# Shortened end of the kernel: the last expert's weighting moved to the vector engine, the final output tile processed in two halves, and a reordering of scalar-engine work in the normalisation loop

A Trainium2 kernel in raw Bass, reviewed for correctness before it was run.

## The reference

~~~python
import numpy as np
import jax
import jax.numpy as jnp
def _softmax(x, axis=-1):
    return jax.nn.softmax(x, axis=axis)
def _gelu(x):
    return jax.nn.gelu(x, approximate=True)
def _silu(x):
    return jax.nn.silu(x)
def _sigmoid(x):
    return jax.nn.sigmoid(x)
def _layernorm(x, axis=-1, eps=1e-05):
    m = jnp.mean(x, axis=axis, keepdims=True)
    v = jnp.var(x, axis=axis, keepdims=True)
    return (x - m) / jnp.sqrt(v + eps)
def _scatter_add(tgt, idx, src, axis=0):
    return tgt.at[idx].add(src)
def _segment_sum(src, seg, n):
    return jax.ops.segment_sum(src, seg, n)
kernel_name = 'mk_sandwich_d1_jaxref_r8_239193'
def setup_inputs(seed: int=0):
    np.random.seed(seed)
    _w = jnp.asarray
    def _L0_attn_setup():
        import jax, jax.numpy as jnp
        import numpy as np
        B, T, D_MODEL, STATE = (4, 512, 128, 32)
        LN_EPS = 1e-05
        def _layernorm(x, w, b):
            mu = jnp.mean(x, axis=-1, keepdims=True)
            var = jnp.mean(jnp.square(x - mu), axis=-1, keepdims=True)
            return (x - mu) * jax.lax.rsqrt(var + LN_EPS) * w + b
        key = jax.random.key(seed)
        ks = jax.random.split(key, 8)
        x = jax.random.normal(ks[0], (B, T, D_MODEL), dtype=jnp.float32)
        bound_d = 1.0 / np.sqrt(D_MODEL)
        bound_n = 1.0 / np.sqrt(STATE)
        Wa_w = jax.random.normal(ks[1], (STATE, D_MODEL), dtype=jnp.float32) * 0.02
        Wa_b = jnp.zeros((STATE,), dtype=jnp.float32)
        WB_w = jax.random.normal(ks[2], (STATE, D_MODEL), dtype=jnp.float32) * 0.02
        WB_b = jax.random.uniform(ks[3], (STATE,), jnp.float32, -bound_d, bound_d)
        WC_w = jax.random.normal(ks[4], (D_MODEL, STATE), dtype=jnp.float32) * 0.02
        WC_b = jax.random.uniform(ks[5], (D_MODEL,), jnp.float32, -bound_n, bound_n)
        log_gamma = jnp.asarray(0.0, dtype=jnp.float32)
        D_skip = jax.random.normal(ks[6], (D_MODEL,), dtype=jnp.float32) * 0.01
        ln_w = jnp.ones((D_MODEL,), dtype=jnp.float32)
        ln_b = jnp.zeros((D_MODEL,), dtype=jnp.float32)
        return {'x': x, 'Wa_w': Wa_w, 'Wa_b': Wa_b, 'log_gamma': log_gamma, 'WB_w': WB_w, 'WB_b': WB_b, 'WC_w': WC_w, 'WC_b': WC_b, 'D_skip': D_skip, 'ln_w': ln_w, 'ln_b': ln_b}
    _L0_attn_in = _L0_attn_setup()
    def _L0_ffn_setup():
        import jax, jax.numpy as jnp
        import numpy as np
        B, S, D = (1, 256, 128)
        I = 256
        E = 8
        K = 2
        LIMIT = 7.0
        ALPHA = 1.702
        EPS = 1e-05
        def _swiglu(h):
            x_glu = jnp.minimum(h[..., ::2], LIMIT)
            x_lin = jnp.clip(h[..., 1::2], -LIMIT, LIMIT)
            return x_glu * jax.nn.sigmoid(ALPHA * x_glu) * (x_lin + 1.0)
        def _moe(t, gate_w, gate_b, mlp1_w, mlp1_b, mlp2_w, mlp2_b):
            T = t.shape[0]
            logits = t @ gate_w + gate_b
            top_v, top_i = jax.lax.top_k(logits, K)
            probs = jax.nn.softmax(top_v, axis=-1)
            w = jnp.zeros((T, E), t.dtype).at[jnp.arange(T)[:, None], top_i].set(probs)
            def body(acc, ew):
                w1, b1, w2, b2, we = ew
                h = _swiglu(t @ w1 + b1)
                y = h @ w2 + b2
                return (acc + we[:, None] * y, None)
            acc0 = jnp.zeros((T, t.shape[1]), t.dtype)
            acc, _ = jax.lax.scan(body, acc0, (mlp1_w, mlp1_b, mlp2_w, mlp2_b, w.T))
            return acc
        key = jax.random.key(seed)
        ks = jax.random.split(key, 4)
        s = 0.02
        return {'x': jax.random.normal(ks[0], (B, S, D), jnp.float32), 'norm_scale': jnp.ones((D,), jnp.float32), 'gate_w': jax.random.normal(ks[1], (D, E), jnp.float32) * s, 'gate_b': jnp.zeros((E,), jnp.float32), 'mlp1_w': jax.random.normal(ks[2], (E, D, 2 * I), jnp.float32) * s, 'mlp1_b': jnp.zeros((E, 2 * I), jnp.float32), 'mlp2_w': jax.random.normal(ks[3], (E, I, D), jnp.float32) * s, 'mlp2_b': jnp.zeros((E, D), jnp.float32)}
    _L0_ffn_in = _L0_ffn_setup()
    _d = {'L0_attn_x': _L0_attn_in['x'], 'L0_attn_Wa_w': _L0_attn_in['Wa_w'], 'L0_attn_Wa_b': _L0_attn_in['Wa_b'], 'L0_attn_log_gamma': _L0_attn_in['log_gamma'], 'L0_attn_WB_w': _L0_attn_in['WB_w'], 'L0_attn_WB_b': _L0_attn_in['WB_b'], 'L0_attn_WC_w': _L0_attn_in['WC_w'], 'L0_attn_WC_b': _L0_attn_in['WC_b'], 'L0_attn_D_skip': _L0_attn_in['D_skip'], 'L0_attn_ln_w': _L0_attn_in['ln_w'], 'L0_attn_ln_b': _L0_attn_in['ln_b'], 'L0_ffn_norm_scale': _L0_ffn_in['norm_scale'], 'L0_ffn_gate_w': _L0_ffn_in['gate_w'], 'L0_ffn_gate_b': _L0_ffn_in['gate_b'], 'L0_ffn_mlp1_w': _L0_ffn_in['mlp1_w'], 'L0_ffn_mlp1_b': _L0_ffn_in['mlp1_b'], 'L0_ffn_mlp2_w': _L0_ffn_in['mlp2_w'], 'L0_ffn_mlp2_b': _L0_ffn_in['mlp2_b']}
    _x0 = _d['L0_attn_x']
    _d['L0_attn_x'] = jax.random.normal(jax.random.fold_in(jax.random.key(seed), 1), (8, 512, 128), dtype=_x0.dtype)
    del _x0
    return _d
def reference(L0_attn_x, L0_attn_Wa_w, L0_attn_Wa_b, L0_attn_log_gamma, L0_attn_WB_w, L0_attn_WB_b, L0_attn_WC_w, L0_attn_WC_b, L0_attn_D_skip, L0_attn_ln_w, L0_attn_ln_b, L0_ffn_norm_scale, L0_ffn_gate_w, L0_ffn_gate_b, L0_ffn_mlp1_w, L0_ffn_mlp1_b, L0_ffn_mlp2_w, L0_ffn_mlp2_b):
    def _L0_attn_ref(x, Wa_w, Wa_b, log_gamma, WB_w, WB_b, WC_w, WC_b, D_skip, ln_w, ln_b):
        import jax, jax.numpy as jnp
        import numpy as np
        B, T, D_MODEL, STATE = (4, 512, 128, 32)
        LN_EPS = 1e-05
        def _layernorm(x, w, b):
            mu = jnp.mean(x, axis=-1, keepdims=True)
            var = jnp.mean(jnp.square(x - mu), axis=-1, keepdims=True)
            return (x - mu) * jax.lax.rsqrt(var + LN_EPS) * w + b
        residual = x
        xn = _layernorm(x, ln_w, ln_b)
        gamma = jax.nn.sigmoid(log_gamma)
        a = gamma * jnp.tanh(jnp.einsum('btd,nd->btn', xn, Wa_w) + Wa_b)
        a_hat = jnp.fft.fft(a, axis=-1)
        mag = jnp.maximum(jnp.abs(a_hat), 1e-08)
        a_hat = a_hat * jax.nn.sigmoid(2.0 * (1.0 - mag))
        u = jnp.einsum('btd,nd->btn', xn, WB_w) + WB_b
        u_hat = jnp.fft.fft(u, axis=-1)
        def combine(c1, c2):
            a1, b1 = c1
            a2, b2 = c2
            return (a1 * a2, a2 * b1 + b2)
        _, h_hat = jax.lax.associative_scan(combine, (a_hat, u_hat), axis=1)
        h = jnp.real(jnp.fft.ifft(h_hat, axis=-1)).astype(x.dtype)
        y = jnp.einsum('btn,dn->btd', h, WC_w) + WC_b + D_skip * residual
        return y
    def _L0_ffn_ref(x, norm_scale, gate_w, gate_b, mlp1_w, mlp1_b, mlp2_w, mlp2_b):
        import jax, jax.numpy as jnp
        import numpy as np
        B, S, D = (1, 256, 128)
        I = 256
        E = 8
        K = 2
        LIMIT = 7.0
        ALPHA = 1.702
        EPS = 1e-05
        def _swiglu(h):
            x_glu = jnp.minimum(h[..., ::2], LIMIT)
            x_lin = jnp.clip(h[..., 1::2], -LIMIT, LIMIT)
            return x_glu * jax.nn.sigmoid(ALPHA * x_glu) * (x_lin + 1.0)
        def _moe(t, gate_w, gate_b, mlp1_w, mlp1_b, mlp2_w, mlp2_b):
            T = t.shape[0]
            logits = t @ gate_w + gate_b
            top_v, top_i = jax.lax.top_k(logits, K)
            probs = jax.nn.softmax(top_v, axis=-1)
            w = jnp.zeros((T, E), t.dtype).at[jnp.arange(T)[:, None], top_i].set(probs)
            def body(acc, ew):
                w1, b1, w2, b2, we = ew
                h = _swiglu(t @ w1 + b1)
                y = h @ w2 + b2
                return (acc + we[:, None] * y, None)
            acc0 = jnp.zeros((T, t.shape[1]), t.dtype)
            acc, _ = jax.lax.scan(body, acc0, (mlp1_w, mlp1_b, mlp2_w, mlp2_b, w.T))
            return acc
        Bx, Sx, Dx = x.shape
        ms = jnp.mean(x * x, axis=-1, keepdims=True)
        t = (x * jax.lax.rsqrt(ms + EPS) * norm_scale).reshape(Bx * Sx, Dx)
        y = _moe(t, gate_w, gate_b, mlp1_w, mlp1_b, mlp2_w, mlp2_b)
        return x + y.reshape(Bx, Sx, Dx)
    x = L0_attn_x
    x = x + _layernorm(_L0_attn_ref(_layernorm(x, axis=-1), L0_attn_Wa_w, L0_attn_Wa_b, L0_attn_log_gamma, L0_attn_WB_w, L0_attn_WB_b, L0_attn_WC_w, L0_attn_WC_b, L0_attn_D_skip, L0_attn_ln_w, L0_attn_ln_b), axis=-1)
    x = x + _layernorm(_L0_ffn_ref(_layernorm(x, axis=-1), L0_ffn_norm_scale, L0_ffn_gate_w, L0_ffn_gate_b, L0_ffn_mlp1_w, L0_ffn_mlp1_b, L0_ffn_mlp2_w, L0_ffn_mlp2_b), axis=-1)
    return x
_drawn_inputs = setup_inputs
def setup_inputs(seed=0):
    import zlib
    import numpy as np
    out = dict(_drawn_inputs(seed))
    spreads = {'L0_attn_Wa_b': (0.0, 0.1),
     'L0_attn_ln_w': (1.0, 0.2),
     'L0_attn_ln_b': (0.0, 0.305),
     'L0_ffn_norm_scale': (1.0, 0.6),
     'L0_ffn_gate_b': (0.0, 0.347),
     'L0_ffn_mlp1_b': (0.0, 0.8),
     'L0_ffn_mlp2_b': (0.0, 0.269)}
    factors = {'L0_ffn_mlp1_w': 4.833, 'L0_ffn_mlp2_w': 4.487}
    for name, (base, spread) in spreads.items():
        noise = np.random.default_rng([zlib.crc32(name.encode()), seed]).standard_normal(out[name].shape)
        drawn = base * np.exp(spread * noise) if base else spread * noise
        out[name] = jnp.asarray(drawn.astype(out[name].dtype))
    for name, factor in factors.items():
        out[name] = (out[name] * factor).astype(out[name].dtype)
    return out
~~~

## The kernel before

This version passed the check below.

Parts that the change does not touch are left out, as marked.

~~~python
from contextlib import ExitStack
import numpy as np
import concourse.bass as bass
from concourse import mybir
ALU = mybir.AluOpType
ACT = mybir.ActivationFunctionType
AX = mybir.AxisListType
F32 = mybir.dt.float32
F32R = mybir.dt.float32r
I32 = mybir.dt.int32
P = 128
B, T, D = 8, 512, 128
NS = 32
BG = 4
NG = B // BG
TT = T // P
NU = NG * TT
UT = BG * P
NE = 8
HB = 2
L = 8
C1 = T // L
C2 = C1 // L
KB = NS // 2 - 1
EPS = 1e-5
ALPHA = 1.702
LIMIT = 7.0
NBANK = 8
def shape_constants():
# ... lines 30 to 46 left out
    rank = np.tile(NE - np.arange(NE), (P, 1))
    return {"ident": np.eye(P), "dft": dft, "idft": idft, "select": select, "rank": rank}
def build(nc, x, wab, bab, log_gamma, wc4, rows2, cols3, gate_w, gate_b, w1, b1, w2, b2x2,
          ident, dft, idft, select, rank, out):
    with ExitStack() as ctx:
        def sb(name, shape, dt=F32):
            return ctx.enter_context(nc.sbuf_tensor(name, shape, dt))
        def sem(name):
            return ctx.enter_context(nc.semaphore(name))
        bank = ctx.enter_context(nc.psum_tensor("bank", [P, NBANK, 512], F32))
        X = sb("X", [P, NU, BG, D])
        R = sb("R", [P, NU, BG, D])
# ... lines 59 to 90 left out
        NT = NU * BG
        NQ = NT // 2
# ... lines 93 to 99 left out
        Z = sb("Z", [P, 2, BG, D])
# ... lines 101 to 115 left out
        S = part(au, 0, 4, L, C1)
# ... lines 117 to 121 left out
        TE = NT * NE
# ... lines 123 to 133 left out
        O = part(tT, 0, BG, D)
# ... lines 135 to 202 left out
        silu_done = sem("silu_done")
        wb_done = sem("wb_done")
        p_done = sem("p_done")
        hi_done = sem("hi_done")
        lo0_done = sem("lo0_done")
        lo1_done = sem("lo1_done")
        pw_done = sem("pw_done")
        y2_done = sem("y2_done")
        yT_done = sem("yT_done")
        tr_done = sem("tr_done")
        clip_done = sem("clip_done")
        o_done = sem("o_done")
        o_bn = sem("o_bn")
        o_stats = sem("o_stats")
        o_pow = sem("o_pow")
        o_neg = sem("o_neg")
        o_scale = sem("o_scale")
        on_done = sem("on_done")
        fin_done = sem("fin_done")
        fin_free = sem("fin_free")
        out_done = sem("out_done")
        block = ctx.enter_context(nc.Block())
        NFIRST, NSMALL = 5, 9
        def zT_bank(n):
            return bank[:, n % 2, :]
        A_BANK, U_BANK, AHAT, UHAT, HT_BANK = 2, 3, 6, 2, 0
        Y_BANKS, LOGITS = 4, 2
        Y2, WB, TR = 4, 5, 7
        def tile_of(b, j):
            return (b // BG) * TT + j, b % BG
        out_v = out.rearrange("(g i) (j p) d -> p g j i d", g=NG, p=P)
        @block.sync
        def _(sp):
            for b in range(B):
                g, i = divmod(b, BG)
                sp.dma_start(X[:, g * TT:(g + 1) * TT, i, :],
                             x[b].rearrange("(j p) d -> p j d", p=P)).then_inc(x_in[b], 16)
            rest = [(rows_s[:], rows2.rearrange("(o r) d -> o r d", o=1).to_broadcast([P, 2, D])),
                    (sel_s, select), (b1_s[:], b1), (b2_s[:], b2x2),
                    (idft_s[:], idft), (wc4_s[:], wc4), (gate_ws[:], gate_w),
                    (gate_bs[:], gate_b.to_broadcast([P, NE])), (rank_s[:], rank)]
            assert len(rest) == NSMALL
            sp.dma_start(dft_s[:], dft).then_inc(dft_in, 16)
            sp.dma_start(w2_st, w2).then_inc(w2_in, 16)
            for dst, src in rest:
                sp.dma_start(dst, src).then_inc(small_in, 16)
            for n in range(0, NE, 4):
                sp.dma_start(w1_st[:, n:n + 4, :], w1[:, n:n + 4, :]).then_inc(w1_in, 16)
            sp.sem_inc(fin_free)
            for u in range(NU):
                sp.wait_ge(fin_done, u + 1)
                sp.dma_start(out_v[:, u // TT, u % TT, :, :], fin[:]).then_inc(out_done, 16)
                sp.wait_ge(out_done, 16 * (u + 1))
                if u < NU - 1:
                    sp.sem_inc(fin_free)
        @block.gpsimd
        def _(pool):
            chain = [0]
            def link(ins):
                chain[0] += 1
                ins.then_inc(pool_chain, 1)
                pool.wait_ge(pool_chain, chain[0])
            def loose(ins):
                chain[0] += 1
                ins.then_inc(pool_chain, 1)
            pool.memset(half[:], -0.5).then_inc(half_set, 1)
            pool.wait_ge(half_set, 1)
            pool.memset(wab_s[:], 0.0).then_inc(wab_zero, 1)
            pool.wait_ge(wab_zero, 1)
            def scales(which, n, counted, done):
                v, m = nrm[:, which, n, :, :], mv[:, which, n, :, :]
                k = 1 if which == 1 else 2
                if which == 0:
                    pool.wait_ge(counted, 3 * (n + 1))
                else:
                    pool.wait_ge(counted, BG * (n + 1))
# ... lines 279 to 283 left out
                link(pool.tensor_tensor(v[:, 2:2 + k, :], v[:, 0:k, :],
                                        half[:].rearrange("p (a b) -> p a b", a=2)[:, 0:k, :], ALU.pow))
                pool.tensor_tensor(v[:, 5, :], v[:, 4, :], v[:, 2, :], ALU.mult).then_inc(done, 1)
            def skip_term(u):
                r = R[:, u, :, :]
                pool.wait_ge(r0_done, BG * (u + 1))
                link(pool.tensor_tensor(r, r, rows_s[:, 0:1, :].to_broadcast([P, BG, D]), ALU.mult))
                pool.tensor_tensor(r, r, rows_s[:, 1:2, :].to_broadcast([P, BG, D]),
                                   ALU.add).then_inc(skip_done, 1)
            def weight_rest(n, rounded, hi, lo, source, done):
                pool.wait_ge(rounded, n + 1)
                pool.tensor_tensor(lo[:, n, :], source[:, n, :], hi[:, n, :].bitcast(F32),
                                   ALU.subtract).then_inc(done, 1)
            for b in range(B):
                scales(0, b, x_stats, x_scales)
# ... lines 299 to 302 left out
                if b == 3:
                    pool.wait_ge(gam_sig, 1)
                    pool.wait_ge(dft_in, 16)
                    pool.tensor_scalar(dftg[:], dft_s[:], gam[:, 1:2], None, ALU.mult).then_inc(gam_scaled, 1)
            for n in range(NE):
                weight_rest(n, w2_round, w2_hi, w2_lo, w2_st, w2_split)
            pool.wait_ge(small_in, 16 * NSMALL)
            pool.tensor_scalar(b1_s[:, :, 1, :], b1_s[:, :, 1, :], 1.0, None, ALU.add).then_inc(setup, 1)
            pool.wait_ge(b2_round, 1)
            pool.tensor_tensor(b2_lo[:], b2_s[:], b2_hi[:].bitcast(F32), ALU.subtract).then_inc(b2_split, 1)
            for n in range(NE):
                weight_rest(n, w1_round, w1_hi, w1_lo, w1_st, w1_split)
# ... lines 315 to 318 left out
            for n in range(NU + 2):
                if n < NU:
                    scales(1, n, y_stats, y_scales)
                if n >= 2:
                    scales(2, n - 2, x1_stats, x1_scales)
            def weigh(s, e, reused):
                pool.wait_ge(p_done, s + 1)
                pool.wait_ge(wb_done, s + 1)
                if reused:
                    pool.wait_ge(lo0_done, s - 1)
                    pool.wait_ge(lo1_done, s - 1)
                for h in range(HB):
                    pool.tensor_tensor(pw[e % 2][:, h, :], prod[:, e % 2, h, :], wb[e % 2][:, 0, :],
                                       ALU.mult).then_inc(pw_done, 1)
            def low_half(s, e):
                pool.wait_ge(hi_done, s * 2 + 1)
                pool.tensor_tensor(pw_lo[:, e % 2, 0, :], pw[e % 2][:, 0, :],
                                   pw_hi[:, e % 2, 0, :].bitcast(F32), ALU.subtract).then_inc(lo0_done, 1)
            def out_scale(v):
                pool.wait_ge(o_stats, v + 1)
                w = nrm[:, 0, 0, :, :]
                pool.tensor_tensor(w[:, 2, :], w[:, 0, :], half[:, 0:BG], ALU.pow).then_inc(o_pow, 1)
                pool.wait_ge(o_pow, v + 1)
                pool.tensor_tensor(w[:, 5, :], w[:, 4, :], w[:, 2, :], ALU.mult).then_inc(o_scale, 1)
            def group(u, first):
                for e in range(NE):
                    s = u * NE + e
                    weigh(s, e, not (first and e < 2))
                    low_half(s, e)
                    if not first and e == 4:
                        out_scale(u - 1)
            group(0, True)
            with pool.Fori(1, NU) as u:
                group(u, False)
            out_scale(NU - 1)
        @block.scalar
        def _(act):
            first = [(ident_s[:], ident), (cols_s[:], cols3), (wab_in, wab), (bab_s[:], bab),
                     (gam[:, 0:1], log_gamma.to_broadcast([P, 1]))]
            assert len(first) == NFIRST
            for dst, src in first:
                act.dma_start(dst, src).then_inc(first_in, 16)
            def normal_x(u):
                g, j = divmod(u, TT)
                act.wait_ge(w1_split, u + 1)
                for i in range(BG):
                    b = g * BG + i
                    act.activation(R[:, u, i, :], X[:, u, i, :], ACT.Identity,
                                   bias=nrm[:, 0, b, 5, j:j + 1],
                                   scale=nrm[:, 0, b, 2, j:j + 1]).then_inc(r0_done, 1)
            def round_weights(n, hi, source, rounded):
                act.activation(hi[:, n, :], source[:, n, :], ACT.Identity).then_inc(rounded, 1)
            def turn_x(b):
                act.wait_ge(zT_done, b + 1)
                if b >= 2:
                    act.wait_ge(proj_done, b - 1)
                act.activation(xnT[:, b % 2, :], zT_bank(b), ACT.Identity, bias=cols_s[:, 1:2],
                               scale=cols_s[:, 0:1]).then_inc(xn_done, 1)
            act.wait_ge(first_in, 16 * NFIRST)
            act.activation(gam[:, 1:2], gam[:, 0:1], ACT.Sigmoid).then_inc(gam_sig, 1)
            for b in range(B + 1):
                if b >= 1:
                    turn_x(b - 1)
                if b in (BG + 1, B):
                    g = 0 if b == BG + 1 else 1
                    act.wait_ge(proj_done, BG * (g + 1))
                    act.activation(au[:, 0, g, :], bank[:, A_BANK + 2 * g, :], ACT.Tanh,
                                   bias=bab_s[:, 0:1]).then_inc(a_done, 1)
                    act.activation(au[:, 1, g, :], bank[:, U_BANK + 2 * g, :], ACT.Identity,
                                   bias=bab_s[:, 1:2]).then_inc(u_done, 1)
                if B - 3 <= b < B:
                    act.wait_ge(w2_in, 16)
                    for n in range(3 * (b - B + 3), min(3 * (b - B + 3) + 3, NE)):
                        round_weights(n, w2_hi, w2_st, w2_round)
                if b == B - 1:
                    act.wait_ge(small_in, 16 * NSMALL)
                    act.activation(b2_hi[:], b2_s, ACT.Identity).then_inc(b2_round, 1)
            act.activation(gam[:, 0:1], half[:, 0:1], ACT.Sqrt, scale=-1.0).then_inc(mag_done, 1)
            act.wait_ge(ahat_done, 1)
            act.activation(sq[:], bank[:, AHAT:AHAT + 2, :], ACT.Square).then_inc(sq_done, 1)
# ... lines 399 to 401 left out
            act.wait_ge(mag_done, 2)
            act.activation(gt[:], gt[:], ACT.Sigmoid, bias=2.0, scale=-2.0).then_inc(gate_done, 1)
            act.wait_ge(uhat_done, 1)
            act.wait_ge(w2_split, NE)
            act.activation(ucol[:], bank[:, UHAT:UHAT + 2, :].rearrange("p r (c l) -> p r l c", l=L),
                           ACT.Identity).then_inc(ucol_done, 1)
            act.wait_ge(guard_done, 2)
            act.activation(areal[:], areal[:], ACT.Sigmoid, bias=2.0, scale=-2.0).then_inc(areal_done, 1)
            act.activation(ureal[:], bank[0:B, UHAT:UHAT + 2, :], ACT.Identity).then_inc(areal_done, 1)
            act.wait_ge(small_in, 16 * NSMALL)
            act.activation(sel_r[:], sel_s, ACT.Identity).then_inc(setup, 1)
            act.wait_ge(w1_in, 32)
            for n in range(NE):
                round_weights(n, w1_hi, w1_st, w1_round)
                if n >= 2:
                    normal_x(n - 2)
            for n in range(NE - 2, NE):
                normal_x(n)
            for g in range(NG):
                act.wait_ge(ih_done, g + 1)
                act.activation(hT[:, g, :].rearrange("p (c l) -> p l c", l=L),
                               bank[:, HT_BANK + g, :].rearrange("p (l c) -> p l c", l=L),
                               ACT.Identity).then_inc(hT_done, 1)
            def route_probs(q):
                tl = slice(q * NQ, (q + 1) * NQ)
                act.wait_ge(gap_done, 2 * (q + 1))
                act.activation(m12[:, 4:6, tl], m12[:, 2:4, tl], ACT.Sigmoid).then_inc(prob_done, 1)
            for n in range(NU + 3):
                if n == NU + 2:
                    route_probs(0)
                if n < NU:
                    act.wait_ge(y_scales, n + 1)
                    for i in range(BG):
                        act.activation(R[:, n, i, :], bank[:, Y_BANKS + n % 4, i * D:(i + 1) * D],
                                       ACT.Identity, bias=nrm[:, 1, n, 5, i:i + 1],
                                       scale=nrm[:, 1, n, 2, i:i + 1]).then_inc(yn_done, 1)
                if 2 <= n < NU + 2:
                    m = n - 2
                    act.wait_ge(x1_scales, m + 1)
                    for i in range(BG):
                        act.activation(R[:, m, i, :], X[:, m, i, :], ACT.Identity,
                                       bias=nrm[:, 2, m, 5, i:i + 1],
                                       scale=nrm[:, 2, m, 2, i:i + 1]).then_inc(r1_done, 1)
                if 3 <= n < NU + 3:
                    m = n - 3
                    act.wait_ge(tTr_done, m + 1)
                    if m >= 2:
                        act.wait_ge(tT_split, m - 1)
                        act.wait_ge(logit_done, m - 1)
                    act.activation(tT[:, m % 2, :], zT_bank(m), ACT.Identity,
                                   scale=cols_s[:, 2:3]).then_inc(tT_done, 1)
                    act.activation(tT_hi[:, m * UT:(m + 1) * UT], zT_bank(m), ACT.Identity,
                                   scale=cols_s[:, 2:3]).then_inc(tT_done, 1)
            def weights_in(n):
                act.wait_ge(wTr_done, n + 1)
                act.activation(wT[:, n * UT:(n + 1) * UT], bank[0:2 * NE, TR, :],
                               ACT.Identity).then_inc(wT_done, 1)
            weights_in(0)
            def linear_half(s, e, h, first):
                k = s * 2 + h
                act.wait_ge(gl_ready, k + 1)
                if h == 0 and not (first and e < 2):
                    act.wait_ge(p_done, s - 1)
                act.activation(lin[:, e % 2, h, :], bank[:, 2 * h + 1, :], ACT.Identity,
                               bias=b1_s[:, e, 1, h:h + 1]).then_inc(l_done, 1)
            def high_half(s, e, h, reused):
                act.wait_ge(pw_done, s * 2 + h + 1)
                if reused and h == 0:
                    act.wait_ge(y2_done, s - 1)
                act.activation(pw_hi[:, e % 2, h, :], pw[e % 2][:, h, :], ACT.Identity).then_inc(hi_done, 1)
            def evacuate_y(v):
                act.wait_ge(y2_done, (v + 1) * NE)
                act.activation(yT[:], bank[:, Y2, :], ACT.Identity).then_inc(yT_done, 1)
            def out_norm(v, tiles):
                act.wait_ge(o_scale, v + 1)
                for i in tiles:
                    act.activation(O[:, i, :], O[:, i, :], ACT.Identity, bias=nrm[:, 0, 0, 5, i:i + 1],
                                   scale=nrm[:, 0, 0, 2, i:i + 1]).then_inc(on_done, 1)
            def group(u, first):
                for e in range(NE):
                    s = u * NE + e
                    act.wait_ge(w_ready, s + 1)
                    if not (first and e < 2):
                        act.wait_ge(pw_done, s * 2 - 2)
                    act.activation(wb[e % 2][:, 0, :], bank[:, WB + e % 2, :], ACT.Copy,
                                   scale=1.0 / ALPHA).then_inc(wb_done, 1)
                    if e == 3 and not first:
                        evacuate_y(u - 1)
                    linear_half(s, e, 0, first)
                    if not (first and e < 2):
                        high_half(s - 2, (e - 2) % NE, 1, not (first and e < 4))
                    if not first and e == 7:
                        out_norm(u - 1, (2, 3))
                    linear_half(s, e, 1, first)
                    if first and e == 0:
                        route_probs(1)
                    act.wait_ge(g_done, s * 2 + 2)
                    act.activation(gact[:, e % 2, :, :], gact[:, e % 2, :, :], ACT.Silu,
                                   scale=ALPHA).then_inc(silu_done, 1)
                    if not (first and e == 0):
                        high_half(s - 1, (e - 1) % NE, 0, not (first and e < 3))
                    if first and e < NU - 1:
                        weights_in(e + 1)
                    if not first and e == 6:
                        out_norm(u - 1, (0, 1))
            group(0, True)
            with act.Fori(1, NU) as u:
                group(u, False)
            high_half(NU * NE - 2, NE - 2, 1, True)
            high_half(NU * NE - 1, NE - 1, 0, True)
            high_half(NU * NE - 1, NE - 1, 1, True)
            evacuate_y(NU - 1)
            out_norm(NU - 1, range(BG))
        @block.vector
        def _(dve):
            chain = [0]
            def link(ins):
                chain[0] += 1
                ins.then_inc(dve_chain, 1)
                dve.wait_ge(dve_chain, chain[0])
            def loose(ins):
                chain[0] += 1
                ins.then_inc(dve_chain, 1)
                return chain[0]
            def stats(tiles, which, n, done):
                part_st = (st_y if which == 1 else st)[:, n % 2, :, :]
                if n >= 2:
                    dve.wait_ge(done, (3 if which == 0 else BG) * (n - 1))
                last = [loose(dve.bn_stats(part_st[:, k, :], tl)) for k, tl in enumerate(tiles)]
                for k in range(BG):
                    dve.wait_ge(dve_chain, last[k])
                    ins = dve.bn_aggr(mv[:, which, n, k, :], part_st[:, k, :])
                    if which == 0:
                        end = loose(ins)
                    else:
                        ins.then_inc(done, 1)
                if which == 0:
                    dve.wait_ge(dve_chain, end)
                    v, m = nrm[:, 0, n, :, :], mv[:, 0, n, :, :]
                    for ins in (dve.tensor_scalar(v[:, 0, :], m[:, :, 1], EPS, None, ALU.add),
                                dve.tensor_scalar(v[:, 1, :], m[:, :, 1], 1.0 + EPS, EPS * EPS,
                                                  ALU.mult, ALU.add),
                                dve.tensor_scalar(v[:, 4, :], m[:, :, 0], -1.0, None, ALU.mult)):
                        ins.then_inc(done, 1)
            def scaled(dst, src, which, n, k, col, done):
                dve.tensor_scalar(dst, src, mv[:, which, n, k, 0:1], nrm[:, which, n, col, k:k + 1],
                                  ALU.subtract, ALU.mult).then_inc(done, 1)
            for b in range(B + 1):
                if b < B:
# ... lines 551 to 559 left out
            dve.wait_ge(sq_done, 1)
            dve.tensor_tensor(gt[:], sq[:, 0, :], sq[:, 1, :], ALU.add).then_inc(mag2_done, 1)
            dve.wait_ge(mag2_done, 1)
            dve.tensor_scalar(gt[:], gt[:], 1e-16, None, ALU.max).then_inc(guard_done, 1)
            dve.wait_ge(abs_done, 1)
            dve.tensor_scalar(areal[:], areal[:], 1e-8, None, ALU.max).then_inc(guard_done, 1)
            dve.wait_ge(gate_done, 1)
            dve.wait_ge(w2_split, NE)
# ... lines 568 to 574 left out
            def real_bins():
                dve.wait_ge(areal_done, 2)
                dve.tensor_tensor(areal[:], bank[0:B, AHAT:AHAT + 2, :], areal[:],
                                  ALU.mult).then_inc(ahat_read, 1)
                dve.wait_ge(ahat_read, 1)
                for r in range(2):
# ... lines 581 to 693 left out
            def route_weights(q):
# ... lines 695 to 701 left out
                dve.tensor_tensor(whl[:, tl, NE:2 * NE], wtok[:, tl, :], whi[:, tl, :].bitcast(F32),
                                  ALU.subtract).then_inc(whl_done, 1)
            for n in range(NU + 4):
                for lag, stage in ((0, y_stat), (1, x1_add), (2, x1_stat), (3, t_norm), (4, t_split)):
# ... lines 706 to 719 left out
            def glu_half(s, e, h, reused):
                if reused and h == 0:
                    dve.wait_ge(p_done, s - 1)
                dve.wait_ge(gl_ready, s * 2 + h + 1)
                dve.tensor_scalar(gact[:, e % 2, h, :], bank[:, 2 * h, :], b1_s[:, e, 0, h:h + 1],
                                  LIMIT, ALU.add, ALU.min).then_inc(g_done, 1)
            def clip(s, e):
                dve.wait_ge(l_done, s * 2 + 2)
                dve.tensor_scalar(lin[:, e % 2, :, :], lin[:, e % 2, :, :], LIMIT + 1.0, 1.0 - LIMIT,
                                  ALU.min, ALU.max).then_inc(clip_done, 1)
            def combine(s, e, reused):
                dve.wait_ge(clip_done, s + 1)
                dve.wait_ge(silu_done, s + 1)
                if reused:
                    dve.wait_ge(pw_done, s * 2 - 2)
                dve.tensor_tensor(prod[:, e % 2, :, :], lin[:, e % 2, :, :], gact[:, e % 2, :, :],
                                  ALU.mult).then_inc(p_done, 1)
            def low_half(s, e):
                dve.wait_ge(hi_done, s * 2 + 2)
                dve.tensor_tensor(pw_lo[:, e % 2, 1, :], pw[e % 2][:, 1, :],
                                  pw_hi[:, e % 2, 1, :].bitcast(F32), ALU.subtract).then_inc(lo1_done, 1)
            def out_in(v):
                dve.wait_ge(tr_done, v + 1)
                dve.tensor_tensor(O[:], bank[:, TR, :].rearrange("p (i d) -> p i d", d=D),
                                  R[:, bass.ds(v, 1), :, :].rearrange("p a i d -> p (a i) d"),
                                  ALU.add).then_inc(o_done, 1)
                dve.wait_ge(o_done, v + 1)
                for i in range(BG):
                    dve.bn_stats(st[:, 0, i, :], O[:, i, :]).then_inc(o_bn, 1)
            def out_aggregate(v):
                for i in range(BG):
                    dve.bn_aggr(mv[:, 0, 0, i, :], st[:, 0, i, :]).then_inc(o_bn, 1)
                dve.wait_ge(o_bn, (v + 1) * 2 * BG)
                dve.tensor_scalar(nrm[:, 0, 0, 4, :], mv[:, 0, 0, :, 0], -1.0, None,
                                  ALU.mult).then_inc(o_neg, 1)
                dve.tensor_scalar(nrm[:, 0, 0, 0, :], mv[:, 0, 0, :, 1], EPS, None,
                                  ALU.add).then_inc(o_stats, 1)
            def out_add(v):
                dve.wait_ge(on_done, BG * (v + 1))
                dve.wait_ge(fin_free, v + 1)
                dve.tensor_tensor(fin[:], O[:], X[:, bass.ds(v, 1), :, :].rearrange("p a i d -> p (a i) d"),
                                  ALU.add).then_inc(fin_done, 1)
            def group(u, first):
                for e in range(NE):
                    s = u * NE + e
                    if not first and e == 5:
                        dve.wait_ge(o_bn, (u - 1) * 2 * BG + BG)
                    if not (first and e == 0):
                        clip(s - 1, (e - 1) % NE)
                    glu_half(s, e, 0, not (first and e < 2))
                    if not (first and e == 0):
                        combine(s - 1, (e - 1) % NE, not (first and e < 3))
                    glu_half(s, e, 1, True)
                    if first and e == 1:
                        route_weights(1)
                    if not (first and e < 2):
                        low_half(s - 2, (e - 2) % NE)
                    if not first and e == 4:
                        out_in(u - 1)
                    if not first and e == 5:
                        out_aggregate(u - 1)
                    if not first and e == 7:
                        out_add(u - 1)
            group(0, True)
            with dve.Fori(1, NU) as u:
                group(u, False)
            clip(NU * NE - 1, NE - 1)
            combine(NU * NE - 1, NE - 1, True)
            low_half(NU * NE - 2, NE - 2)
            low_half(NU * NE - 1, NE - 1)
            out_in(NU - 1)
            dve.wait_ge(o_bn, (NU - 1) * 2 * BG + BG)
            out_aggregate(NU - 1)
            out_add(NU - 1)
        @block.tensor
        def _(pe):
            pe.wait_ge(first_in, 16 * NFIRST)
            def turn_four(dst, src, done):
                for i in range(BG):
                    last = pe.transpose(dst[:, i * P:(i + 1) * P], src(i), ident_s[:])
                last.then_inc(done, 1)
            def transform(g):
                for done, to, table, k in ((a_done, AHAT, dftg, 0), (u_done, UHAT, dft_s, 1)):
                    pe.wait_ge(done, g + 1)
                    for r in range(2):
                        last = pe.matmul(bank[:, to + r, :], table[:, r, g, :], au[:, k, g, :],
                                         start=(g == 0), stop=(g == NG - 1))
                    if g == NG - 1:
                        last.then_inc((ahat_done, uhat_done)[k], 1)
            for b in range(B + 1):
                if b < B:
                    pe.wait_ge(z_done, TT * (b + 1))
                    if b >= 2:
                        pe.wait_ge(xn_done, b - 1)
                    turn_four(zT_bank(b), lambda i: Z[:, b % 2, i, :], zT_done)
                if b >= 1:
# ... lines 816 to 819 left out
                    for r in range(2):
                        last = pe.matmul(bank[:, A_BANK + 2 * g + r, :], wab_s[:, r, i, :],
                                         xnT[:, (b - 1) % 2, :], start=(i == 0), stop=(i == BG - 1))
                    last.then_inc(proj_done, 1)
            pe.wait_ge(dft_in, 16)
            pe.wait_ge(gam_scaled, 1)
# ... lines 826 to 838 left out
            for g in range(NG):
                for r in range(2):
                    last = pe.matmul(bank[:, HT_BANK + g, :], idft_s[:, r, g, :],
                                     S[:, r, :, :].rearrange("p l c -> p (l c)"),
                                     start=(r == 0), stop=(r == 1))
                last.then_inc(ih_done, 1)
            def project(n):
                g, j = divmod(n, TT)
                pe.wait_ge(hT_done, g + 1)
                pe.matmul(bank[:, Y_BANKS + n % 4, :], hT[:, g, j * P:(j + 1) * P], wc4_s[:],
                          start=False, stop=True).then_inc(y_done, 1)
            def turn_t(n):
                pe.wait_ge(t_done, BG * (n + 1))
                pe.wait_ge(hT_done, NG)
                if n >= 2:
                    pe.wait_ge(tT_done, 2 * (n - 1))
                turn_four(zT_bank(n), lambda i: Z[:, n % 2, i, :], tTr_done)
            def logits(n):
                pe.wait_ge(tT_done, 2 * n + 1)
                pe.wait_ge(hT_done, NG)
                for i in range(BG):
                    q, t = divmod(n * BG + i, NQ)
                    last = pe.matmul(bank[:, LOGITS + q, t * NE:(t + 1) * NE], tT[:, n % 2, i * P:(i + 1) * P],
                                     gate_ws[:], start=True, stop=True)
                last.then_inc(logit_done, 1)
            for n in range(4):
                project(n)
# ... lines 866 to 873 left out
            def turn_weights(n):
                pe.wait_ge(whl_done, 2 * (n // TT + 1))
                if n >= 1:
                    pe.wait_ge(wT_done, n)
                for i in range(BG):
                    last = pe.transpose(bank[0:2 * NE, TR, i * P:(i + 1) * P],
                                        whl[:, n * BG + i, :], ident_s[:])
                last.then_inc(wTr_done, 1)
            turn_weights(0)
            def weights_out(u, e):
                pe.matmul(bank[:, WB + e % 2, :], sel_r[:, e, :], wT[:, bass.ds(u * UT, UT)],
                          start=True, stop=True).then_inc(w_ready, 1)
            def mlp1_half(u, s, e, h, first):
                k = s * 2 + h
                if first and e == 0 and h == 1:
                    pe.wait_ge(logit_read, 2)
                if not (first and e == 0):
                    pe.wait_ge(g_done, k - 1)
                    pe.wait_ge(l_done, k - 1)
                hi, lo = tT_hi[:, bass.ds(u * UT, UT)], tT_lo[:, bass.ds(u * UT, UT)]
                for r in range(2):
# ... lines 895 to 899 left out
                    last = pe.matmul(dst, wlo_, hi, start=False, stop=True)
                last.then_inc(gl_ready, 1)
            def mlp2(u, s, e, first):
                if e == 0 and not first:
                    pe.wait_ge(yT_done, u)
                pe.wait_ge(lo0_done, s + 1)
                pe.wait_ge(lo1_done, s + 1)
                y = bank[:, Y2, :]
                for h in range(HB):
# ... lines 909 to 913 left out
                if e == 0:
                    for part in (b2_hi, b2_lo):
                        last = pe.matmul(bank[:, Y2, :], part[:], wT[:, bass.ds(u * UT, UT)],
                                         start=False, stop=False)
                last.then_inc(y2_done, 1)
            def turn_y(v):
                pe.wait_ge(yT_done, v + 1)
                turn_four(bank[:, TR, :], lambda i: yT[:, i * P:(i + 1) * P], tr_done)
            def group(u, first):
                for e in range(NE):
                    s = u * NE + e
                    if not (first and e < 2):
                        pe.wait_ge(wb_done, s - 1)
                    mlp1_half(u, s, e, 0, first)
                    weights_out(u, e)
                    mlp1_half(u, s, e, 1, first)
                    if e >= 3:
                        mlp2(u, s - 3, e - 3, first)
                    elif not first:
                        mlp2(u - 1, s - 3, e + NE - 3, False)
                    if e == 3 and not first:
                        turn_y(u - 1)
                    if first and e < NU - 1:
                        turn_weights(e + 1)
            pe.wait_ge(setup, 2)
            pe.wait_ge(b2_split, 1)
            pe.wait_ge(w1_split, NE)
            pe.wait_ge(w2_split, NE)
            pe.wait_ge(tT_done, 2 * NU)
            pe.wait_ge(tT_split, 1)
            pe.wait_ge(wT_done, 1)
            group(0, True)
            pe.wait_ge(tT_split, NU)
            with pe.Fori(1, NU) as u:
                group(u, False)
            mlp2(NU - 1, NU * NE - 3, NE - 3, False)
            mlp2(NU - 1, NU * NE - 2, NE - 2, False)
            mlp2(NU - 1, NU * NE - 1, NE - 1, False)
            turn_y(NU - 1)
def kernel(**inputs):
    import concourse.bacc as bacc
    from concourse.bass_utils import run_bass_kernel_spmd
    a = {k.split("_", 2)[2]: np.asarray(v) for k, v in inputs.items()}
    f = a["x"].dtype
    wc4 = np.zeros((P, BG * D), f)
    for i in range(BG):
        wc4[i * NS:(i + 1) * NS, i * D:(i + 1) * D] = a["WC_w"].T
    arrays = {
        "x": a["x"],
        "wab": np.stack([a["Wa_w"].T, a["WB_w"].T], 1),
        "bab": np.stack([np.tile(a["Wa_b"], BG), np.tile(a["WB_b"], BG)], 1),
        "log_gamma": a["log_gamma"].reshape(1, 1),
        "wc4": wc4,
        "rows2": np.stack([a["D_skip"], a["WC_b"]]),
        "cols3": np.stack([a["ln_w"], a["ln_b"], a["norm_scale"]], 1),
        "gate_w": a["gate_w"],
        "gate_b": a["gate_b"].reshape(1, NE),
        "w1": a["mlp1_w"].reshape(NE, D, HB * P, 2).transpose(1, 0, 3, 2).reshape(P, NE, 2 * HB * P),
        "b1": a["mlp1_b"].reshape(NE, HB, P, 2).transpose(2, 0, 3, 1),
        "w2": a["mlp2_w"].reshape(NE, HB, P, D).transpose(2, 0, 1, 3).reshape(P, NE, HB * D),
# ... lines 974 to 980 left out
    for name in order:
        arr = np.ascontiguousarray(arrays[name])
        feeds[f"in_{name}"] = arr
        args.append(nc.dram_tensor(f"in_{name}", arr.shape, mybir.dt.from_np(arr.dtype),
                                   kind="ExternalInput").ap())
    args.append(nc.dram_tensor("out_0", (B, T, D), F32, kind="ExternalOutput").ap())
# ... lines 987 to 990 left out
~~~

## The change

The change shortens the serial tail after the last expert. The final product weighting and low-part subtraction move from GpSimd to VectorE. The last MLP2 accumulates its high parts before the low parts arrive. The closing transpose, layer norm, residual add and store run in two halves of two tiles each, so that PE, ACT, DVE, Pool and the store overlap. In the normalisation loop the scalar engine now evacuates the transposed activations before it rewrites the residual.

~~~diff
--- before.py
+++ after.py
@@ -220,8 +220,18 @@
         on_done = sem("on_done")
         fin_done = sem("fin_done")
         fin_free = sem("fin_free")
         out_done = sem("out_done")
+        last_yT = sem("last_yT")
+        last_tr = sem("last_tr")
+        last_o = sem("last_o")
+        last_bn = sem("last_bn")
+        last_aggr = sem("last_aggr")
+        last_stats = sem("last_stats")
+        last_pow = sem("last_pow")
+        last_scale = sem("last_scale")
+        last_norm = sem("last_norm")
+        last_fin = sem("last_fin")
         block = ctx.enter_context(nc.Block())
         NFIRST, NSMALL = 5, 9
         def zT_bank(n):
             return bank[:, n % 2, :]
@@ -229,8 +239,11 @@
         Y_BANKS, LOGITS = 4, 2
         Y2, WB, TR = 4, 5, 7
         def tile_of(b, j):
             return (b // BG) * TT + j, b % BG
+        HT2 = BG // 2
+        def half_of(q):
+            return slice(q * HT2, (q + 1) * HT2)
         out_v = out.rearrange("(g i) (j p) d -> p g j i d", g=NG, p=P)
         @block.sync
         def _(sp):
             for b in range(B):
@@ -248,14 +261,18 @@
                 sp.dma_start(dst, src).then_inc(small_in, 16)
             for n in range(0, NE, 4):
                 sp.dma_start(w1_st[:, n:n + 4, :], w1[:, n:n + 4, :]).then_inc(w1_in, 16)
             sp.sem_inc(fin_free)
-            for u in range(NU):
+            for u in range(NU - 1):
                 sp.wait_ge(fin_done, u + 1)
                 sp.dma_start(out_v[:, u // TT, u % TT, :, :], fin[:]).then_inc(out_done, 16)
                 sp.wait_ge(out_done, 16 * (u + 1))
-                if u < NU - 1:
-                    sp.sem_inc(fin_free)
+                sp.sem_inc(fin_free)
+            for q in range(2):
+                sp.wait_ge(last_fin, q + 1)
+                sp.dma_start(out_v[:, NG - 1, TT - 1, half_of(q), :],
+                             fin[:, half_of(q), :]).then_inc(out_done, 16)
+            sp.wait_ge(out_done, 16 * (NU + 1))
         @block.gpsimd
         def _(pool):
             chain = [0]
             def link(ins):
@@ -339,19 +356,26 @@
                 w = nrm[:, 0, 0, :, :]
                 pool.tensor_tensor(w[:, 2, :], w[:, 0, :], half[:, 0:BG], ALU.pow).then_inc(o_pow, 1)
                 pool.wait_ge(o_pow, v + 1)
                 pool.tensor_tensor(w[:, 5, :], w[:, 4, :], w[:, 2, :], ALU.mult).then_inc(o_scale, 1)
-            def group(u, first):
+            def group(u, first, last):
                 for e in range(NE):
                     s = u * NE + e
-                    weigh(s, e, not (first and e < 2))
-                    low_half(s, e)
+                    if not (last and e == NE - 1):
+                        weigh(s, e, not (first and e < 2))
+                        low_half(s, e)
                     if not first and e == 4:
                         out_scale(u - 1)
-            group(0, True)
-            with pool.Fori(1, NU) as u:
-                group(u, False)
-            out_scale(NU - 1)
+            group(0, True, False)
+            with pool.Fori(1, NU - 1) as u:
+                group(u, False, False)
+            group(NU - 1, False, True)
+            for q in range(2):
+                pool.wait_ge(last_stats, 2 * (q + 1))
+                w = nrm[:, 0, 1 + q, :, 0:HT2]
+                pool.tensor_tensor(w[:, 2, :], w[:, 0, :], half[:, 0:HT2], ALU.pow).then_inc(last_pow, 1)
+                pool.wait_ge(last_pow, q + 1)
+                pool.tensor_tensor(w[:, 5, :], w[:, 4, :], w[:, 2, :], ALU.mult).then_inc(last_scale, 1)
         @block.scalar
         def _(act):
             first = [(ident_s[:], ident), (cols_s[:], cols3), (wab_in, wab), (bab_s[:], bab),
                      (gam[:, 0:1], log_gamma.to_broadcast([P, 1]))]
@@ -434,15 +458,8 @@
                     for i in range(BG):
                         act.activation(R[:, n, i, :], bank[:, Y_BANKS + n % 4, i * D:(i + 1) * D],
                                        ACT.Identity, bias=nrm[:, 1, n, 5, i:i + 1],
                                        scale=nrm[:, 1, n, 2, i:i + 1]).then_inc(yn_done, 1)
-                if 2 <= n < NU + 2:
-                    m = n - 2
-                    act.wait_ge(x1_scales, m + 1)
-                    for i in range(BG):
-                        act.activation(R[:, m, i, :], X[:, m, i, :], ACT.Identity,
-                                       bias=nrm[:, 2, m, 5, i:i + 1],
-                                       scale=nrm[:, 2, m, 2, i:i + 1]).then_inc(r1_done, 1)
                 if 3 <= n < NU + 3:
                     m = n - 3
                     act.wait_ge(tTr_done, m + 1)
                     if m >= 2:
@@ -451,8 +468,15 @@
                     act.activation(tT[:, m % 2, :], zT_bank(m), ACT.Identity,
                                    scale=cols_s[:, 2:3]).then_inc(tT_done, 1)
                     act.activation(tT_hi[:, m * UT:(m + 1) * UT], zT_bank(m), ACT.Identity,
                                    scale=cols_s[:, 2:3]).then_inc(tT_done, 1)
+                if 3 <= n < NU + 3:
+                    m = n - 3
+                    act.wait_ge(x1_scales, m + 1)
+                    for i in range(BG):
+                        act.activation(R[:, m, i, :], X[:, m, i, :], ACT.Identity,
+                                       bias=nrm[:, 2, m, 5, i:i + 1],
+                                       scale=nrm[:, 2, m, 2, i:i + 1]).then_inc(r1_done, 1)
             def weights_in(n):
                 act.wait_ge(wTr_done, n + 1)
                 act.activation(wT[:, n * UT:(n + 1) * UT], bank[0:2 * NE, TR, :],
                                ACT.Identity).then_inc(wT_done, 1)
@@ -509,10 +533,17 @@
                 group(u, False)
             high_half(NU * NE - 2, NE - 2, 1, True)
             high_half(NU * NE - 1, NE - 1, 0, True)
             high_half(NU * NE - 1, NE - 1, 1, True)
-            evacuate_y(NU - 1)
-            out_norm(NU - 1, range(BG))
+            act.wait_ge(y2_done, NU * NE)
+            for q in range(2):
+                cols = slice(q * HT2 * P, (q + 1) * HT2 * P)
+                act.activation(yT[:, cols], bank[:, Y2, cols], ACT.Identity).then_inc(last_yT, 1)
+            for q in range(2):
+                act.wait_ge(last_scale, q + 1)
+                act.activation(O[:, q * HT2, :], O[:, q * HT2, :], ACT.Identity,
+                               bias=nrm[:, 0, 1 + q, 5, 0:1],
+                               scale=nrm[:, 0, 1 + q, 2, 0:1]).then_inc(last_norm, 1)
         @block.vector
         def _(dve):
             chain = [0]
             def link(ins):
@@ -784,14 +815,44 @@
             with dve.Fori(1, NU) as u:
                 group(u, False)
             clip(NU * NE - 1, NE - 1)
             combine(NU * NE - 1, NE - 1, True)
+            dve.wait_ge(wb_done, NU * NE)
+            dve.wait_ge(p_done, NU * NE)
+            dve.wait_ge(pw_done, HB * (NU * NE - 1))
+            dve.wait_ge(lo0_done, NU * NE - 2)
+            e = (NE - 1) % 2
+            for h in range(HB):
+                dve.tensor_tensor(pw[e][:, h, :], prod[:, e, h, :], wb[e][:, 0, :], ALU.mult).then_inc(pw_done, 1)
             low_half(NU * NE - 2, NE - 2)
+            dve.wait_ge(hi_done, HB * NU * NE - 1)
+            dve.wait_ge(lo0_done, NU * NE - 1)
+            dve.tensor_tensor(pw_lo[:, e, 0, :], pw[e][:, 0, :], pw_hi[:, e, 0, :].bitcast(F32),
+                              ALU.subtract).then_inc(lo0_done, 1)
             low_half(NU * NE - 1, NE - 1)
-            out_in(NU - 1)
-            dve.wait_ge(o_bn, (NU - 1) * 2 * BG + BG)
-            out_aggregate(NU - 1)
-            out_add(NU - 1)
+            for q in range(2):
+                dve.wait_ge(last_tr, q + 1)
+                dve.tensor_tensor(O[:, half_of(q), :],
+                                  bank[:, q, 0:HT2 * P].rearrange("p (i d) -> p i d", d=D),
+                                  R[:, NU - 1, half_of(q), :], ALU.add).then_inc(last_o, 1)
+                dve.wait_ge(last_o, q + 1)
+                for i in range(HT2):
+                    dve.bn_stats(st[:, 1, q * HT2 + i, :], O[:, q * HT2 + i, :]).then_inc(last_bn, 1)
+                for i in range(HT2):
+                    dve.wait_ge(last_bn, q * HT2 + i + 1)
+                    dve.bn_aggr(mv[:, 0, 1 + q, i, :], st[:, 1, q * HT2 + i, :]).then_inc(last_aggr, 1)
+                dve.wait_ge(last_aggr, (q + 1) * HT2)
+                w, m = nrm[:, 0, 1 + q, :, 0:HT2], mv[:, 0, 1 + q, 0:HT2, :]
+                dve.tensor_scalar(w[:, 0, :], m[:, :, 1], EPS, None, ALU.add).then_inc(last_stats, 1)
+                dve.tensor_scalar(w[:, 4, :], m[:, :, 0], -1.0, None, ALU.mult).then_inc(last_stats, 1)
+            dve.wait_ge(fin_free, NU)
+            for q in range(2):
+                dve.wait_ge(last_scale, q + 1)
+                k = q * HT2 + 1
+                scaled(O[:, k, :], O[:, k, :], 0, 1 + q, 1, 2, last_norm)
+                dve.wait_ge(last_norm, 2 * (q + 1))
+                dve.tensor_tensor(fin[:, half_of(q), :], O[:, half_of(q), :], X[:, NU - 1, half_of(q), :],
+                                  ALU.add).then_inc(last_fin, 1)
         @block.tensor
         def _(pe):
             pe.wait_ge(first_in, 16 * NFIRST)
             def turn_four(dst, src, done):
@@ -947,10 +1008,27 @@
             with pe.Fori(1, NU) as u:
                 group(u, False)
             mlp2(NU - 1, NU * NE - 3, NE - 3, False)
             mlp2(NU - 1, NU * NE - 2, NE - 2, False)
-            mlp2(NU - 1, NU * NE - 1, NE - 1, False)
-            turn_y(NU - 1)
+            pe.wait_ge(hi_done, HB * NU * NE)
+            e = NE - 1
+            for h in range(HB):
+                for w in (w2_hi, w2_lo):
+                    pe.matmul(bank[:, Y2, :], w[:, e, h * D:(h + 1) * D], pw_hi[:, e % 2, h, :],
+                              start=False, stop=False)
+            for h, done in ((0, lo0_done), (1, lo1_done)):
+                pe.wait_ge(done, NU * NE)
+                last = pe.matmul(bank[:, Y2, :], w2_hi[:, e, h * D:(h + 1) * D], pw_lo[:, e % 2, h, :],
+                                 start=False, stop=(h == HB - 1))
+            last.then_inc(y2_done, 1)
+            pe.wait_ge(g_done, HB * NU * NE)
+            pe.wait_ge(l_done, HB * NU * NE)
+            for q in range(2):
+                pe.wait_ge(last_yT, q + 1)
+                for i in range(HT2):
+                    k = q * HT2 + i
+                    last = pe.transpose(bank[:, q, i * P:(i + 1) * P], yT[:, k * P:(k + 1) * P], ident_s[:])
+                last.then_inc(last_tr, 1)
 def kernel(**inputs):
     import concourse.bacc as bacc
     from concourse.bass_utils import run_bass_kernel_spmd
     a = {k.split("_", 2)[2]: np.asarray(v) for k, v in inputs.items()}
~~~

## The check

The check is the build for the chip, then a run in the instruction-level simulator with its race detector on. The run must end, and the outputs must be finite and agree with the reference within bounds. The ways it can end:

A. it passes
B. a data race: two accesses to the same memory (SBUF, PSUM or DRAM) that nothing orders, a PSUM bank conflict among them
C. a semaphore race: a wait that different increments can meet, or an increment or clear that is not ordered with a wait and can change what the wait sees
D. deadlock or hang: instructions wait on each other for ever, whether the build finds the cycle, the simulator stops, or the run times out
E. NaN or inf turns up in an output or on the way
F. wrong values: finite, but they differ from the reference by more than the check allows
G. a read of memory that was never written or still holds another tile's data, or an access out of bounds
H. the build refuses the kernel: no space, an operand or instruction that the hardware rules do not allow, or a check of the builder such as low-precision accumulation
I. the chip stops the program with an error

## The review, before the run

Constants: NU = 8, NE = 8, BG = 4, HB = 2, HT2 = 2. The last step is s = 63.

**Semaphores that gained a second producer.**
- `pw_done`: Pool now stops after s = 62, at 126. DVE executes `dve.wait_ge(pw_done, HB * (NU * NE - 1))`, which is 126, before adding 127 and 128. The order is fixed.
- `lo0_done`: Pool reaches 63. DVE waits for 63 before its own increment to 64. The order is fixed.
- `last_norm`: ACT increments it once per half, and DVE increments it once per half through `scaled(..., last_norm)`. DVE then executes `dve.wait_ge(last_norm, 2 * (q + 1))`. This needs working out.

Call ACT's increments A0 and A1, and DVE's D0 and D1. DVE issues D0 and then waits for 2, meaning A0 plus D0.

ACT issues A1 after `act.wait_ge(last_scale, 2)`. Pool posts that value after `last_stats` reaches 4. DVE posted both halves' `last_stats` in the earlier loop, before it issued D0. So nothing orders A1 after D0, or after DVE's wait for 2.

A0 plus A1 therefore also make 2 while D0 is still in flight. The following add reads `O[:, half_of(0), :]`, including `O[:, 1, :]`, which D0 writes. The Trainium skill's VectorE page says back-to-back DVE instructions do not make a read after a write safe without a semaphore. That wait is the only protection here, and it does not name D0.

The likely timing is benign, since A1 queues behind A0. The ordering is still not guaranteed. The q = 1 wait for 4 needs all four increments and is sound.

**DVE's takeover of s = 63.**
- `prod` is covered by `p_done` 64 and `wb[1]` by `wb_done` 64.
- Overwriting `pw[1]` needs the s = 61 readers finished. `lo0_done` 62 covers Pool. DVE's own `low_half(61)` precedes `combine(63)`, whose `p_done` is awaited. ACT's reads are covered by `hi_done` 124.
- `pw_lo[:, 1, 0]` was last read by mlp2(61). `hi_done` 127 implies ACT saw `y2_done` 62.
- No cycle appears. ACT's `high_half(62, 1)` needs only 126, from Pool. `high_half(63, 0)` needs 127 and `y2_done` 62, and PE reaches that from earlier low halves.

**PE tail.**
- `hi_done` 128, `lo0_done` 64 and `lo1_done` 64 precede the matching matmuls. The six products use `start=False` on the open Y2 group, and `y2_done` reaches 64.
- Transposes go to banks 0 and 1, the old MLP1 banks. `g_done` 128 and `l_done` 128 show both readers finished. DVE reads bank 0 while PE writes bank 1, so no bank is shared.
- `yT` halves are disjoint columns. `y2_done` 64 follows `turn_y(6)` in PE order, so the overwrite is safe.

**Statistics.** `last_o`, `last_bn`, `last_aggr`, `last_stats`, `last_pow` and `last_scale` each have one producer, and the counts match. `nrm[:, 0, 1 + q]`, `mv[:, 0, 1 + q]` and `st[:, 1]` are retired first-phase slots. Local indices 0 and 1 match tiles `q * HT2` and `q * HT2 + 1`. Subtract-then-multiply on DVE equals ACT's scale and bias.

**Store.** `fin_free` is 1 + 7 = 8 and DVE waits for 8. `out_done` is 112 + 32 = 144 = 16 × 9. The two final stores share the semaphore, but only the total is awaited, and they read disjoint halves of `fin`.

**Normalisation reorder.** R is still rewritten after `x1_scales`, for m = 0..7. The formula `1.0 + EPS, EPS * EPS` suggests that t is computed from X directly, so transposition need not wait on `r1_done`. The hidden `t_norm` leaves a small deadlock risk.

**Build.** Ten more semaphores and ordinary operand shapes look safe.

The least trusted place is the first `last_norm` wait. A detector should report the ambiguous wait itself. It could instead report the read of `O` as a data race.

A 0.10, B 0.11, C 0.72, D 0.03, E 0.01, F 0.01, G 0.01, H 0.01, I 0.00

Forecast: C.

## The result

The version failed with a semaphore race.

~~~text
SemaphoreRace: Activation (I-1202) increments semaphore 203:last_norm from 3 to 4 and is not ordered after DVE (I-2385)'s wait for it >= 2, which can be met by DVE (I-2383) (incremented it to 2) and also by this update: on hardware the wait may pass after either.
~~~

## The repair

A later version passed the same check. Against the failing version:

~~~diff
--- before.py
+++ after.py
@@ -223,19 +223,20 @@
         out_done = sem("out_done")
         last_yT = sem("last_yT")
         last_tr = sem("last_tr")
         last_o = sem("last_o")
         last_bn = sem("last_bn")
         last_aggr = sem("last_aggr")
         last_stats = sem("last_stats")
         last_pow = sem("last_pow")
         last_scale = sem("last_scale")
-        last_norm = sem("last_norm")
+        last_norm0 = sem("last_norm0")
+        last_norm1 = sem("last_norm1")
         last_fin = sem("last_fin")
         block = ctx.enter_context(nc.Block())
         NFIRST, NSMALL = 5, 9
         def zT_bank(n):
             return bank[:, n % 2, :]
         A_BANK, U_BANK, AHAT, UHAT, HT_BANK = 2, 3, 6, 2, 0
         Y_BANKS, LOGITS = 4, 2
         Y2, WB, TR = 4, 5, 7
         def tile_of(b, j):
@@ -536,19 +537,19 @@
             high_half(NU * NE - 1, NE - 1, 1, True)
             act.wait_ge(y2_done, NU * NE)
             for q in range(2):
                 cols = slice(q * HT2 * P, (q + 1) * HT2 * P)
                 act.activation(yT[:, cols], bank[:, Y2, cols], ACT.Identity).then_inc(last_yT, 1)
             for q in range(2):
                 act.wait_ge(last_scale, q + 1)
                 act.activation(O[:, q * HT2, :], O[:, q * HT2, :], ACT.Identity,
                                bias=nrm[:, 0, 1 + q, 5, 0:1],
-                               scale=nrm[:, 0, 1 + q, 2, 0:1]).then_inc(last_norm, 1)
+                               scale=nrm[:, 0, 1 + q, 2, 0:1]).then_inc(last_norm0, 1)
         @block.vector
         def _(dve):
             chain = [0]
             def link(ins):
                 chain[0] += 1
                 ins.then_inc(dve_chain, 1)
                 dve.wait_ge(dve_chain, chain[0])
             def loose(ins):
                 chain[0] += 1
@@ -842,20 +843,21 @@
                     dve.bn_aggr(mv[:, 0, 1 + q, i, :], st[:, 1, q * HT2 + i, :]).then_inc(last_aggr, 1)
                 dve.wait_ge(last_aggr, (q + 1) * HT2)
                 w, m = nrm[:, 0, 1 + q, :, 0:HT2], mv[:, 0, 1 + q, 0:HT2, :]
                 dve.tensor_scalar(w[:, 0, :], m[:, :, 1], EPS, None, ALU.add).then_inc(last_stats, 1)
                 dve.tensor_scalar(w[:, 4, :], m[:, :, 0], -1.0, None, ALU.mult).then_inc(last_stats, 1)
             dve.wait_ge(fin_free, NU)
             for q in range(2):
                 dve.wait_ge(last_scale, q + 1)
                 k = q * HT2 + 1
-                scaled(O[:, k, :], O[:, k, :], 0, 1 + q, 1, 2, last_norm)
-                dve.wait_ge(last_norm, 2 * (q + 1))
+                scaled(O[:, k, :], O[:, k, :], 0, 1 + q, 1, 2, last_norm1)
+                dve.wait_ge(last_norm0, q + 1)
+                dve.wait_ge(last_norm1, q + 1)
                 dve.tensor_tensor(fin[:, half_of(q), :], O[:, half_of(q), :], X[:, NU - 1, half_of(q), :],
                                   ALU.add).then_inc(last_fin, 1)
         @block.tensor
         def _(pe):
             pe.wait_ge(first_in, 16 * NFIRST)
             def turn_four(dst, src, done):
                 for i in range(BG):
                     last = pe.transpose(dst[:, i * P:(i + 1) * P], src(i), ident_s[:])
                 last.then_inc(done, 1)
~~~

## Why

The fault is one semaphore, `last_norm`, fed by two engines. ACT increments it after normalising tile `q * HT2` of each half. DVE increments it through `scaled(O[:, k, :], O[:, k, :], 0, 1 + q, 1, 2, last_norm)` with `k = q * HT2 + 1`. DVE then executes `dve.wait_ge(last_norm, 2 * (q + 1))` and adds both tiles into `fin`.

Call the increments A0 and A1 (ACT, q = 0 and 1) and D0 and D1 (DVE). The first wait, for 2, is meant to be A0 plus D0.

A1 is held only by `act.wait_ge(last_scale, q + 1)`, which is 2 at q = 1. Pool posts that second `last_scale` after `pool.wait_ge(last_stats, 2 * (q + 1))`, which is 4. DVE posts all four `last_stats` increments in its first q loop, which ends before the second q loop issues D0. No edge therefore runs from D0, or from the wait for 2, to A1. A0 and A1 can bring the count to 2 without D0.

The message can be counted out. There are four increments in all. D1 follows the wait for 2, so the DVE increment to 2, I-2383, is D0. The ACT increment from 3 to 4, I-1202, is the last of the four. ACT issues A0 before A1 from one in-order queue, so it is A1. That leaves A0 for 1 and D1 for 3.

In the simulated order the wait was met as intended. The checker objects because A1 is "not ordered after" that wait and could have met it.

The second wait, for 4, needs all four increments and is sound. The first cannot be met by A1 without A0, so the operand left unprotected is `O[:, 1, :]`, written by D0 and read by the following add. Another line widens the gap. `dve.wait_ge(fin_free, NU)` holds DVE before D0 until the store of u = 6 is finished, and ACT has no such wait.

The repair gives each producer its own semaphore. `last_norm0` is incremented only by ACT and `last_norm1` only by DVE's `scaled`. The single wait becomes `dve.wait_ge(last_norm0, q + 1)` and `dve.wait_ge(last_norm1, q + 1)`. A value of 1 on `last_norm1` now requires D0, and a value of 1 on `last_norm0` requires A0. A1 may still run early, but it can no longer stand in for D0. This restores the missing order, so it is a cure and not a way to quiet the checker.

Every line of the repair serves this split: the two declarations, the two increments and the two waits. Nothing else changed. The other new parts of the tail, including the handovers of `pw_done` and `lo0_done` from Pool to DVE, are unchanged in the version that passed.

The evidence does not settle whether the failing version's output values were right in the simulator. It also does not settle how often A1 would overtake D0 in time.

## On a chip

It could do harm: if A0 and A1 land before D0 completes, the add can follow D0 in DVE's queue with no effective wait between them, and may read part of `O[:, 1, :]` before its normalised values land and store wrong values. The add is still issued after D0 and also reads `O[:, 0, :]`, so whether any element would be stale, and how many, is not known. This rests on the code's missing order and on the Trainium skill's "VectorE: DVE Perf Modes" page, which reports stale same-engine reads between consecutive DVE instructions without a semaphore, measured on a per-partition scalar and on the last columns of a tile just written. No chip run is shown, and the timing needed may be rare.

## The review in hindsight

The review was right in letter and cause. The deciding step was to follow A1 back through `last_scale` to `last_stats`, and to see that DVE posts both halves' statistics before D0. From there it wrote "A0 plus A1 therefore also make 2 while D0 is still in flight". It also cleared the wait for 4 correctly, and separated `last_norm` from `pw_done` and `lo0_done`, where DVE waits for Pool's full count before adding its own.

One remark is weak: "The likely timing is benign, since A1 queues behind A0." That compares A1 with A0, but the race is between A1 and D0. DVE passes `dve.wait_ge(fin_free, NU)` before D0 and ACT does not, so a late store of u = 6 would let both ACT increments arrive before D0 is even issued. The review checked the `fin_free` count but did not connect it to this race.

## What to carry to other kernels

When work of one stage is split over two engines, list every increment of the semaphore they share and ask which subsets reach each wait's threshold. If one engine's next increment is ordered neither after the wait nor after the other's counted increment, it can stand in for the other's missing one; use one semaphore per producer and wait on each. A handover is different: there the second producer waits for the first one's full count before adding to it. Also look for waits that hold only one of the producers, since they let the other run ahead.
